# A change to a kernel

A Trainium2 kernel in Tile for eight cores. Each change is traced through the code before it is run; then its result is given, and at the end why.

## The inputs

From the reference program:

~~~python
kernel_name = 'mk_prb_d1_jaxref_r8_18aa20'
~~~

The reference program's inputs, by name, type and shape, before any split over the cores:

~~~text
L0_attn_x: bfloat16 [2, 1024, 256]
L0_attn_wq_down: bfloat16 [256, 192]
L0_attn_wq_nope: bfloat16 [192, 2048]
L0_attn_wq_rope: bfloat16 [192, 1024]
L0_attn_wkv_down: bfloat16 [256, 64]
L0_attn_wv_up: bfloat16 [64, 3072]
L0_attn_wk_nope: bfloat16 [64, 2048]
L0_attn_wk_rope: bfloat16 [64, 1024]
L0_attn_wo: bfloat16 [3072, 256]
L0_ffn_gate_w: bfloat16 [32, 256]
L0_ffn_w_gate_proj: bfloat16 [32, 96, 256]
L0_ffn_w_up_proj: bfloat16 [32, 96, 256]
L0_ffn_w_down_proj: bfloat16 [32, 256, 96]
~~~

## The kernel

This version passes the check below.

~~~python
import numpy as np
import ml_dtypes
import concourse.bass as bass
import concourse.tile as tile
from concourse import mybir
from concourse.kernels.custom_comms.mesh import tile_mesh_allgather_device, tile_mesh_alltoall_device
BF = mybir.dt.bfloat16
F32 = mybir.dt.float32
ACT = mybir.ActivationFunctionType
ALU = mybir.AluOpType
AX = mybir.AxisListType
ET = mybir.EngineType
G4 = ("core_b", "hbm")
CORES = [list(range(8))]
def input_shard_spec():
    return {
        "L0_attn_x": ("core_a", None, None),
        "L0_attn_wq_nope": (None, G4),
        "L0_attn_wq_rope": (None, G4),
        "L0_attn_wv_up": (None, G4),
        "L0_attn_wk_nope": (None, G4),
        "L0_attn_wk_rope": (None, G4),
        "L0_attn_wo": (G4, None),
        "L0_ffn_w_gate_proj": (G4, None, None),
        "L0_ffn_w_up_proj": (G4, None, None),
        "L0_ffn_w_down_proj": (G4, None, None),
    }
def _tables():
    inv = 1.0 / 10000.0 ** (np.arange(0, 64, 2, dtype=np.float32) / np.float32(64))
    fr = np.outer(np.arange(1024, dtype=np.float32), inv).astype(np.float32)
    c = np.cos(fr).T
    s = np.sin(fr).T
    cos = np.concatenate([c, c, c, c], 0)
    sin = np.concatenate([-s, s, -s, s], 0)
    return cos.astype(ml_dtypes.bfloat16), sin.astype(ml_dtypes.bfloat16)
def _consts():
    k = np.zeros((128, 288), np.float32)
    k[:, 0:128] = np.eye(128)
    k[:, 128:256] = 0.25 * np.eye(128)
    for r in range(8):
        for p in range(16):
            k[r * 16 + p, 256 + (r // 4) * 16 + p] = 1.0
    return k.astype(ml_dtypes.bfloat16)
def kernel(tc, ins, outs):
    nc = tc.nc
    out = outs[0]
    x = ins["L0_attn_x"]
    SCALE = 1.0 / 192.0**0.5
    RLO, RHI = 1e-30, 1e25
    cos_np, sin_np = _tables()
    cos_d = nc.inline_tensor(cos_np, name="ropecos")
    sin_d = nc.inline_tensor(sin_np, name="ropesin")
    k_d = nc.inline_tensor(_consts(), name="kconsts")
    with (
        tc.tile_pool(name="cst", bufs=1) as cp,
        tc.tile_pool(name="wrk", bufs=3) as wp,
        tc.tile_pool(name="pss", bufs=2, space=bass.MemoryType.PSUM) as psS,
        tc.tile_pool(name="psa", bufs=2, space=bass.MemoryType.PSUM) as psA,
        tc.tile_pool(name="psb", bufs=2, space=bass.MemoryType.PSUM) as psB,
        nc.allow_non_contiguous_dma(reason="weight layouts"),
    ):
        def big():
            return psS.tile([128, 1024], F32, name="s")
        def pa(dt=F32):
            return psA.tile([128, 512 if dt == F32 else 1024], dt, name="a")
        def pb(dt=F32):
            return psB.tile([128, 512 if dt == F32 else 1024], dt, name="b")
        xs = cp.tile([128, 8, 256], BF, name="xs")
        xv = x[0].rearrange("(j p) c -> p j c", p=128)
        nc.sync.dma_start(out=xs[:, 0:4, :], in_=xv[:, 0:4, :])
        nc.sync.dma_start(out=xs[:, 4:8, :], in_=xv[:, 4:8, :])
        kc = cp.tile([128, 288], BF, name="kc")
        nc.scalar.dma_start(out=kc[:], in_=k_d[:, :])
        ident = kc[:, 0:128]
        qident = kc[:, 128:256]
        sel = kc[:, 256:288]
        wqd = cp.tile([128, 2, 192], BF, name="wqd")
        nc.scalar.dma_start(out=wqd[:], in_=ins["L0_attn_wq_down"].rearrange("(h c) r -> c h r", c=128))
        wkn = cp.tile([64, 512], BF, name="wkn")
        nc.gpsimd.dma_start(out=wkn[:], in_=ins["L0_attn_wk_nope"][:, :])
        gw = cp.tile([32, 256], BF, name="gw")
        nc.gpsimd.dma_start(out=gw[:], in_=ins["L0_ffn_gate_w"][:, :])
        wqn = cp.tile([96, 2, 512], BF, name="wqn")
        nc.scalar.dma_start(out=wqn[:], in_=ins["L0_attn_wq_nope"].rearrange("(h r) n -> r h n", r=96))
        wg = cp.tile([128, 6, 256], BF, name="wg")
        wu = cp.tile([128, 6, 256], BF, name="wu")
        nc.sync.dma_start(out=wg[:], in_=ins["L0_ffn_w_gate_proj"].rearrange("e i c -> (e i) c").rearrange("(p k) c -> p k c", k=6))
        wqr = cp.tile([96, 2, 256], BF, name="wqr")
        nc.sync.dma_start(out=wqr[:], in_=ins["L0_attn_wq_rope"].rearrange("(h r) n -> r h n", r=96))
        wkvd = cp.tile([128, 2, 2, 64], BF, name="wkvd")
        nc.sync.dma_start(out=wkvd[:, :, 0, :], in_=ins["L0_attn_wkv_down"].rearrange("(h c) r -> c h r", c=128))
        wkr = cp.tile([64, 256], BF, name="wkr")
        nc.gpsimd.dma_start(out=wkr[:], in_=ins["L0_attn_wk_rope"][:, :])
        nc.sync.dma_start(out=wu[:], in_=ins["L0_ffn_w_up_proj"].rearrange("e i c -> (e i) c").rearrange("(p k) c -> p k c", k=6))
        cosT = cp.tile([128, 1024], BF, name="cosT")
        sinT = cp.tile([128, 1024], BF, name="sinT")
        nc.sync.dma_start(out=cosT[:], in_=cos_d[:, :])
        nc.sync.dma_start(out=sinT[:], in_=sin_d[:, :])
        wd = cp.tile([128, 2, 8, 96], BF, name="wd")
        for hh in range(2):
            nc.sync.dma_start(out=wd[:, hh, :, :], in_=ins["L0_ffn_w_down_proj"][:, hh * 128:(hh + 1) * 128, :].rearrange("e c i -> c e i"))
        wvu = cp.tile([64, 768], BF, name="wvu")
        nc.gpsimd.dma_start(out=wvu[:], in_=ins["L0_attn_wv_up"][:, :])
        wo = cp.tile([96, 8, 256], BF, name="wo")
        nc.sync.dma_start(out=wo[:], in_=ins["L0_attn_wo"].rearrange("(n d) c -> d n c", d=96))
        eps = cp.tile([128, 8], F32, name="eps")
        nc.gpsimd.memset(eps[:], 1e-5)
        mhalf = cp.tile([128, 8], F32, name="mhalf")
        nc.gpsimd.memset(mhalf[:], -0.5)
        va = cp.tile([128, 8, 65], BF, name="va")
        nc.gpsimd.memset(va[:, :, 64:65], 1.0)
        pid = nc.vector.partition_id()
        loc0 = nc.vector.snap((pid % 4) * 8)
        st = cp.tile([128, 8, 6], F32, name="st")
        mv = cp.tile([128, 8, 2], F32, name="mv")
        rstd = cp.tile([128, 8], F32, name="rstd")
        nbias = cp.tile([128, 8], F32, name="nbias")
        xn = cp.tile([128, 8, 256], BF, name="xn")
        xnT = cp.tile([128, 2, 1024], BF, name="xnT")
        wqdT = cp.tile([96, 2, 256], BF, name="wqdT")
        gwT = cp.tile([128, 2, 32], BF, name="gwT")
        wknT = cp.tile([128, 4, 64], BF, name="wknT")
        chT = cp.tile([128, 4, 256], BF, name="chT")
        bq = cp.tile([128, 2, 2, 2, 64], BF, name="bq")
        wqrP = cp.tile([128, 2, 256], BF, name="wqrP")
        wkrP = cp.tile([64, 4, 2, 32], BF, name="wkrP")
        wkrS = cp.tile([64, 2, 2, 32], BF, name="wkrS")
        wqrS = cp.tile([128, 2, 128], BF, name="wqrS")
        wgT = cp.tile([128, 6, 2, 2, 128], BF, name="wgT")
        wgTf = wgT[:].rearrange("p a b k e -> p (a b k) e")
        wdT = cp.tile([128, 6, 256], BF, name="wdT")
        wvT = cp.tile([96, 2, 4, 64], BF, name="wvT")
        wvo = cp.tile([128, 2, 256], BF, name="wvo")
        latT = cp.tile([128, 1024], BF, name="latT")
        KT = cp.tile([128, 4, 1024], BF, name="KT")
        QT = cp.tile([128, 4, 1024], BF, name="QT")
        hT = cp.tile([128, 6, 1024], BF, name="hT")
        wexp = cp.tile([128, 1024], BF, name="wexp")
        vcopy = lambda o, i: nc.vector.tensor_copy(out=o, in_=i)
        acopy = lambda o, i: nc.scalar.copy(o, i)
        with tc.manual_schedule(engines={ET.PE, ET.Activation, ET.Pool, ET.DVE}):
            def bn(j):
                nc.vector.bn_stats(out=st[:, j, :], in_=xs[:, j, :])
            def ag(j):
                nc.vector.bn_aggr(out=mv[:, j, :], in_=st[:, j, :])
            def rs_(hf):
                sl = slice(4 * hf, 4 * hf + 4)
                nc.gpsimd.tensor_tensor(out=rstd[:, sl], in0=mv[:, sl, 1], in1=eps[:, sl], op=ALU.add)
                nc.gpsimd.tensor_tensor(out=rstd[:, sl], in0=rstd[:, sl], in1=mhalf[:, sl], op=ALU.pow)
            def xtrans(hf, ev):
                pt = pa(BF)
                for ch in range(2):
                    for jj in range(4):
                        nc.tensor.transpose(pt[:, ch * 512 + jj * 128: ch * 512 + (jj + 1) * 128], xn[:, 4 * hf + jj, ch * 128:(ch + 1) * 128], ident)
                ev(xnT[:, :, hf * 512:(hf + 1) * 512], pt[:].rearrange("p (a b) -> p a b", a=2))
            blocks = [(w, ch, k) for k in range(6) for w in range(2) for ch in range(2)]
            def wtrans(n0, ev):
                pt = pb(BF)
                for n in range(8):
                    w, ch, k = blocks[n0 + n]
                    nc.tensor.transpose(pt[:, n * 128:(n + 1) * 128], (wg, wu)[w][:, k, ch * 128:(ch + 1) * 128], ident)
                ev(wgTf[:, n0:n0 + 8, :], pt[:].rearrange("p (a b) -> p a b", a=8))
            def wdtrans(k0, nk, ev):
                pt = pb(BF)
                for k in range(nk):
                    for hh in range(2):
                        nc.tensor.transpose(pt[:, k * 256 + hh * 128:k * 256 + (hh + 1) * 128], wd[:, hh, :, :].rearrange("p e (i k) -> p (e i) k", k=6)[:, :, k0 + k], ident)
                ev(wdT[:, k0:k0 + nk, :], pt[:, 0:nk * 256].rearrange("p (a b) -> p a b", a=nk))
            junk = cp.tile([128, 512], BF, name="junk")
            nc.vector.memset(junk[:], 0.0)
            pj = big()
            for i in range(9):
                nc.tensor.matmul(pj[:, 0:512], junk[:, 0:128], junk[:], start=True, stop=True)
            bn(0)
            bn(1)
            for j in range(2, 8):
                ag(j - 2)
                bn(j)
                if j == 5:
                    rs_(0)
            ag(6)
            ag(7)
            rs_(1)
            nc.gpsimd.tensor_copy(out=wkvd[:, :, 1, :], in_=wkvd[:, :, 0, :])
            for j in range(2):
                wv_ = wkr[:].rearrange("p (h f j) -> p h f j", h=4, j=2)[:, :, :, j]
                nc.gpsimd.tensor_copy(out=wkrP[:, :, j, :], in_=wv_)
                nc.gpsimd.tensor_copy(out=wkrS[:, :, 1 - j, :], in_=wv_[:, 0:2, :])
            ptw = pb(BF)
            for ch in range(2):
                for q in range(2):
                    nc.tensor.transpose(ptw[0:96, (q * 2 + ch) * 128:(q * 2 + ch + 1) * 128], wqd[:, ch, q * 96:(q + 1) * 96], ident)
            acopy(wqdT[:].rearrange("p a b -> p (a b)"), ptw[0:96, 0:512])
            ptn = pa(BF)
            for h in range(4):
                nc.tensor.transpose(ptn[:, h * 64: (h + 1) * 64], wkn[:, h * 128:(h + 1) * 128], ident[0:64, 0:64])
            for ch in range(2):
                nc.tensor.transpose(ptn[:, 256 + ch * 32: 256 + ch * 32 + 32], gw[:, ch * 128:(ch + 1) * 128], ident[0:32, 0:32])
            acopy(wknT[:].rearrange("p a b -> p (a b)"), ptn[:, 0:256])
            acopy(gwT[:].rearrange("p a b -> p (a b)"), ptn[:, 256:320])
            for hf in range(2):
                for j in range(4 * hf, 4 * hf + 4):
                    nc.vector.tensor_scalar(xn[:, j, :], xs[:, j, :], mv[:, j, 0:1], rstd[:, j:j + 1], ALU.subtract, ALU.mult)
            pc = big()
            for h in range(4):
                for q in range(2):
                    nc.tensor.matmul(pc[:, h * 256:(h + 1) * 256], wqn[:, q, h * 128:(h + 1) * 128], wqdT[:, q, :], start=q == 0, stop=q == 1)
            acopy(chT[:], pc[:].rearrange("p (a b) -> p a b", a=4))
            xtrans(0, acopy)
            xtrans(1, vcopy)
            pr = pb()
            for ch in range(2):
                for q in range(2):
                    nc.tensor.matmul(pr[:, ch * 256:(ch + 1) * 256], wqdT[:, q, ch * 128:(ch + 1) * 128], wqr[:, q, :], start=q == 0, stop=q == 1)
            for j in range(2):
                acopy(wqrP[:].rearrange("p a (h j f) -> p (a h) j f", h=4, j=2)[:, :, j, :],
                      pr[:].rearrange("p (ah f j) -> p ah f j", ah=8, j=2)[:, :, :, j])
                vcopy(wqrS[:].rearrange("p a (h j f) -> p a h j f", h=2, j=2)[:, :, :, 1 - j, :],
                      pr[:].rearrange("p (a h f j) -> p a h f j", a=2, h=4, j=2)[:, :, 0:2, :, j])
        with tc.manual_schedule(engines={ET.Pool}):
            pb_ = pa()
            for h in range(4):
                for ch in range(2):
                    o = ch * 256 + (h // 2) * 128 + (1 - h % 2) * 64
                    nc.tensor.matmul(pb_[:, o:o + 64], chT[:, h, ch * 128:(ch + 1) * 128], wknT[:, h, :], start=True, stop=True)
            def unit(u):
                J, k = 1 - u // 6, u % 6
                js = slice(J * 512, (J + 1) * 512)
                pg = pa()
                pu = pb()
                for ch in range(2):
                    nc.tensor.matmul(pg[:], wgT[:, k, 0, ch, :], xnT[:, ch, js], start=ch == 0, stop=ch == 1)
                for ch in range(2):
                    nc.tensor.matmul(pu[:], wgT[:, k, 1, ch, :], xnT[:, ch, js], start=ch == 0, stop=ch == 1)
                th = wp.tile([128, 512], F32, name="th", bufs=3)
                sg = wp.tile([128, 512], BF, name="sg", bufs=3)
                uw = wp.tile([128, 512], BF, name="uw", bufs=8)
                nc.scalar.activation(th[:], pg[:], ACT.Tanh, scale=0.5)
                nc.vector.scalar_tensor_tensor(out=sg[:], in0=th[:], scalar=1.0, in1=pg[:], op0=ALU.add, op1=ALU.mult)
                nc.vector.tensor_tensor(out=uw[:], in0=pu[:], in1=sg[:], op=ALU.mult)
                (nc.vector if u > 9 else nc.gpsimd).tensor_tensor(out=hT[:, k, js], in0=uw[:], in1=wexp[:, js], op=ALU.mult)
            pk = big()
            pl = pa()
            for J in range(2):
                for ch in range(2):
                    nc.tensor.matmul(pk[:, J * 512:(J + 1) * 512], wkvd[:, ch, :, :].rearrange("p a b -> p (a b)"), xnT[:, ch, J * 512:(J + 1) * 512], start=ch == 0, stop=ch == 1)
            for j in range(8):
                for ch in range(2):
                    nc.tensor.matmul(pl[:, j * 32:(j + 1) * 32], xnT[:, ch, j * 128:(j + 1) * 128], gwT[:, ch, :], start=ch == 0, stop=ch == 1)
            wtrans(0, acopy)
            lg = cp.tile([128, 8, 32], F32, name="lg")
            vcopy(lg[:].rearrange("p a b -> p (a b)"), pl[:, 0:256])
            acopy(latT[:], pk[:])
            acopy(bq[:].rearrange("p a b c d -> p (a b c d)"), pb_[:])
            ropes = {}
            def rope_start(which, pair, t2eng=None):
                pp = big()
                for J in range(2):
                    o = pp[:, J * 512:(J + 1) * 512]
                    if which == "k":
                        nc.tensor.matmul(o, wkrP[:, 2 * pair:2 * pair + 2, :, :].rearrange("p a b c -> p (a b c)"), latT[0:64, J * 512:(J + 1) * 512], start=True, stop=True)
                    else:
                        for ch in range(2):
                            nc.tensor.matmul(o, wqrP[:, ch, pair * 128:(pair + 1) * 128], xnT[:, ch, J * 512:(J + 1) * 512], start=ch == 0, stop=ch == 1)
                raw = wp.tile([128, 1024], BF, name="raw")
                acopy(raw[:], pp[:])
                sw = wp.tile([128, 1024], BF, name="sw")
                for a in range(4 if pair else 0):
                    b = a ^ 1
                    nc.sync.dma_start(out=sw[b * 32:(b + 1) * 32, :], in_=raw[a * 32:(a + 1) * 32, :])
                t2 = wp.tile([128, 1024], BF, name="t2")
                ropes[which, pair] = (raw, sw, t2)
            def rope_sw(which):
                pp = big()
                for J in range(2):
                    o = pp[:, J * 512:(J + 1) * 512]
                    if which == "k":
                        nc.tensor.matmul(o, wkrS[:].rearrange("p a b c -> p (a b c)"), latT[0:64, J * 512:(J + 1) * 512], start=True, stop=True)
                    else:
                        for ch in range(2):
                            nc.tensor.matmul(o, wqrS[:, ch, :], xnT[:, ch, J * 512:(J + 1) * 512], start=ch == 0, stop=ch == 1)
                raw, sw, t2 = ropes[which, 0]
                ropes[which, 0] = (raw, pp, t2)
            def rope_t2(which, pair, eng):
                raw, sw, t2 = ropes[which, pair]
                eng.tensor_tensor(out=t2[:], in0=sw[:], in1=sinT[:], op=ALU.mult)
            def rope_mul(which, pair):
                raw, sw, t2 = ropes[which, pair]
                t1 = wp.tile([128, 1024], BF, name="t1")
                nc.vector.tensor_tensor(out=t1[:], in0=raw[:], in1=cosT[:], op=ALU.mult)
                ropes[which, pair] = (t1, sw, t2)
            def rope_end(which, pair):
                dst = KT if which == "k" else QT
                t1, sw, t2 = ropes[which, pair]
                for q in range(2):
                    s = slice(q * 64, (q + 1) * 64)
                    nc.vector.tensor_tensor(out=dst[s, 2 * pair + q, :], in0=t1[s, :], in1=t2[s, :], op=ALU.add)
            def qabs(pair):
                pp = big()
                for J in range(2):
                    for ch in range(2):
                        nc.tensor.matmul(pp[:, J * 512:(J + 1) * 512], bq[:, ch, pair, :, :].rearrange("p a b -> p (a b)"), xnT[:, ch, J * 512:(J + 1) * 512], start=ch == 0, stop=ch == 1)
                acopy(QT[64:128, 2 * pair, :], pp[64:128, :])
                acopy(QT[0:64, 2 * pair + 1, :], pp[0:64, :])
            def latcopy(h, eng):
                lo = 64 if h % 2 == 0 else 0
                eng.tensor_copy(out=KT[lo:lo + 64, h, :], in_=latT[lo:lo + 64, :])
            top = cp.tile([128, 8, 8], F32, name="top")
            for j in range(8):
                nc.vector.max(out=top[:, j, :], in_=lg[:, j, :])
            lgl = cp.tile([128, 8, 8], F32, name="lgl")
            vcopy(lgl[:], lg[:, :, bass.ds(loc0, 8)])
            dt_ = cp.tile([128, 8, 16], F32, name="dt_")
            mx = top[:, :, 0:1].broadcast_to([128, 8, 8])
            nc.vector.tensor_tensor(out=dt_[:, :, 0:8], in0=top[:], in1=mx, op=ALU.subtract)
            nc.vector.tensor_tensor(out=dt_[:, :, 8:16], in0=lgl[:], in1=mx, op=ALU.subtract)
            ex = cp.tile([128, 8, 16], F32, name="ex")
            nc.scalar.activation(ex[:], dt_[:], ACT.Exp)
            rope_start("q", 0)
            rope_sw("q")
            msk = cp.tile([128, 8, 8], F32, name="msk")
            nc.vector.tensor_tensor(out=msk[:], in0=lgl[:], in1=top[:, :, 7:8].broadcast_to([128, 8, 8]), op=ALU.is_ge)
            latcopy(0, nc.vector)
            sm = cp.tile([128, 8], F32, name="sm")
            nc.vector.tensor_reduce(out=sm[:], in_=ex[:, :, 0:8], axis=AX.X, op=ALU.add)
            nc.vector.tensor_tensor(out=msk[:], in0=msk[:], in1=ex[:, :, 8:16], op=ALU.mult)
            nc.vector.reciprocal(out=sm[:], in_=sm[:])
            latcopy(1, nc.gpsimd)
            latcopy(2, nc.gpsimd)
            latcopy(3, nc.gpsimd)
            nc.vector.scalar_tensor_tensor(out=msk[:], in0=msk[:], scalar=0.5, in1=sm[:].unsqueeze(2).broadcast_to([128, 8, 8]), op0=ALU.mult, op1=ALU.mult)
            wrep = cp.tile([128, 64, 16], BF, name="wrep")
            vcopy(wrep[:], msk[:].rearrange("p a b -> p (a b)").unsqueeze(2).broadcast_to([128, 64, 16]))
            wtrans(8, acopy)
            rope_t2("q", 0, nc.vector)
            rope_mul("q", 0)
            rope_start("k", 0)
            pt = pa(BF)
            for j in range(8):
                nc.tensor.transpose(pt[:, j * 128:(j + 1) * 128], wrep[:, j * 8:(j + 1) * 8, :].rearrange("p a b -> p (a b)"), ident)
            acopy(wexp[:], pt[:])
            rope_sw("k")
            rope_t2("k", 0, nc.vector)
            wtrans(16, acopy)
            rope_mul("k", 0)
            qabs(0)
            rope_end("k", 0)
            pv = pa()
            for i in range(8):
                for ch in range(2):
                    nc.tensor.matmul(pv[:, i * 64:(i + 1) * 64], xnT[:, ch, i * 128:(i + 1) * 128], wkvd[:, ch, 0, :], start=ch == 0, stop=ch == 1)
            acopy(va[:, :, 0:64], pv[:].rearrange("p (a b) -> p a b", a=8))
            groups = {
                "B": [[(0, 0), (1, 256), (2, 512), (3, 768)]],
                "J": [[(0, 0), (1, 512)], [(2, 0), (3, 512)], [(4, 0), (5, 512), (7, 896)], [(6, 0)]],
            }
            T0 = {"A": 0, "B": 256, "J": 512}
            TN = {"A": 2, "B": 2, "J": 4}
            loc = {}
            pcs = {}
            ctxn = {}
            cT = {}
            po = {}
            part = {}
            rsall = cp.tile([128, 32], F32, name="rsall")
            rscol = {"J": 0, "B": 16, "A": 24}
            def mask(P, off):
                nc.gpsimd.affine_select(out=P[:, off:off + 128], in_=P[:, off:off + 128], pattern=[[1, 128]], compare_op=ALU.is_ge, fill=0.0, base=0, channel_multiplier=-1)
            def smm(ps, blk, h, i, off):
                t0 = max(T0[blk], 128 * i)
                w = T0[blk] + 128 * TN[blk] - t0
                nc.tensor.matmul(ps[:, off:off + w], KT[:, h, i * 128:(i + 1) * 128], QT[:, h, t0:t0 + w], start=True, stop=True)
                return t0, off + w
            def scores(blk, h, g):
                ps = big()
                P = wp.tile([128, 1024], BF, name="P", bufs=12)
                tot = 0
                for i, off in groups[blk][g]:
                    t0, e = smm(ps, blk, h, i, off)
                    loc[blk, h, i] = (P, off, t0)
                    tot = max(tot, e)
                nc.scalar.activation(P[:, 0:tot], ps[:, 0:tot], ACT.Exp, scale=SCALE)
                for i, off in groups[blk][g]:
                    if 128 * i >= T0[blk]:
                        mask(P, off)
            def scoresA(pair):
                ps = big()
                P = wp.tile([128, 1024], BF, name="P", bufs=12)
                for q in range(2):
                    for i, off in ((0, q * 512), (1, q * 512 + 256)):
                        t0, e = smm(ps, "A", 2 * pair + q, i, off)
                        loc["A", 2 * pair + q, i] = (P, off, t0)
                nc.scalar.activation(P[:].rearrange("p (q s) -> p q s", q=2)[:, :, 0:384], ps[:].rearrange("p (q s) -> p q s", q=2)[:, :, 0:384], ACT.Exp, scale=SCALE)
                for q in range(2):
                    mask(P, q * 512)
                    mask(P, q * 512 + 256)
            def pvmm(blk, h, jjs):
                if (blk, h) not in pcs:
                    pcs[blk, h] = pa()
                pc = pcs[blk, h]
                for jj in jjs:
                    j = T0[blk] // 128 + jj
                    for i in range(j + 1):
                        P, off, t0 = loc[blk, h, i]
                        o = off + 128 * j - t0
                        nc.tensor.matmul(pc[:, jj * 65:jj * 65 + 65], P[:, o:o + 128], va[:, i, :], start=i == 0, stop=i == j)
            def norm(blk, h):
                n = TN[blk]
                if blk not in ctxn:
                    ctxn[blk] = cp.tile([128, n, 256], BF, name="ctxn" + blk)
                    cT[blk] = cp.tile([128, 2, n * 128], BF, name="cT" + blk)
                pcv = pcs[blk, h][:, 0:n * 65].rearrange("p (a b) -> p a b", a=n)
                c0 = rscol[blk] + h * n
                rs = rsall[:, c0:c0 + n]
                nc.vector.reciprocal(out=rs, in_=pcv[:, :, 64])
                nc.vector.tensor_tensor(out=ctxn[blk][:, :, h * 64:(h + 1) * 64], in0=pcv[:, :, 0:64], in1=rs.unsqueeze(2).broadcast_to([128, n, 64]), op=ALU.mult)
            def ctxT(blk, pair):
                n = TN[blk]
                pt = pa(BF)
                for jj in range(n):
                    nc.tensor.transpose(pt[:, jj * 128:(jj + 1) * 128], ctxn[blk][:, jj, pair * 128:(pair + 1) * 128], ident)
                vcopy(cT[blk][:, pair, :], pt[:, 0:n * 128])
            def tailA():
                pc = big()
                pcv = pc[:].rearrange("p (h j b) -> p h j b", h=4, j=2)
                rs = rsall[:, 24:32].rearrange("p (h j) -> p h j", h=4)
                ctxn["A"] = cp.tile([128, 2, 256], BF, name="ctxnA")
                cT["A"] = cp.tile([128, 2, 256], BF, name="cTA")
                cv = ctxn["A"][:].rearrange("p j (h c) -> p h j c", h=4)
                for hp in range(2):
                    for h in (2 * hp, 2 * hp + 1):
                        for j in range(2):
                            for i in range(j + 1):
                                P, off, t0 = loc["A", h, i]
                                o = off + 128 * j - t0
                                nc.tensor.matmul(pcv[:, h, j, 0:65], P[:, o:o + 128], va[:, i, :], start=i == 0, stop=i == j)
                    sl = slice(2 * hp, 2 * hp + 2)
                    nc.vector.reciprocal(out=rs[:, sl, :], in_=pcv[:, sl, :, 64])
                    nc.vector.tensor_tensor(out=cv[:, sl, :, :], in0=pcv[:, sl, :, 0:64], in1=rs[:, sl, :].unsqueeze(3).broadcast_to([128, 2, 2, 64]), op=ALU.mult)
                okr = cp.tile([128, 32], F32, name="okr")
                okn = cp.tile([128, 1], F32, name="okn")
                part["A"] = cp.tile([128, 516], BF, name="partA")
                nc.vector.tensor_scalar(okr[:], rsall[:], RLO, None, ALU.is_ge)
                nc.vector.scalar_tensor_tensor(out=okr[:], in0=rsall[:], scalar=RHI, in1=okr[:], op0=ALU.is_le, op1=ALU.mult)
                nc.vector.tensor_reduce(out=okn[:], in_=okr[:], axis=AX.X, op=ALU.add)
                nc.vector.tensor_scalar(part["A"][:, 512:516], okn[:].broadcast_to([128, 4]), -1.0, 32.0, ALU.mult, ALU.add)
                pt = pa(BF)
                for hp in range(2):
                    for jj in range(2):
                        nc.tensor.transpose(pt[:, hp * 256 + jj * 128:hp * 256 + (jj + 1) * 128], ctxn["A"][:, jj, hp * 128:(hp + 1) * 128], ident)
                    vcopy(cT["A"][:, hp, :], pt[:, hp * 256:(hp + 1) * 256])
            def down(blk, jp):
                po[blk, jp] = pb()
                t0 = T0[blk] // 128 + 2 * jp
                nc.tensor.matmul(po[blk, jp][:], qident, xs[:, t0:t0 + 2, :].rearrange("p a b -> p (a b)"), start=True, stop=False)
                for q in range(2):
                    for k in range(6):
                        nc.tensor.matmul(po[blk, jp][:, q * 256:(q + 1) * 256], hT[:, k, (t0 + q) * 128:(t0 + q + 1) * 128], wdT[:, k, :], start=False, stop=False)
            def proj(blk, pair):
                for jj in range(TN[blk]):
                    nc.tensor.matmul(po[blk, jj // 2][:, (jj % 2) * 256:(jj % 2 + 1) * 256], cT[blk][:, pair, jj * 128:(jj + 1) * 128], wvo[:, pair, :], start=False, stop=pair == 1 and jj % 2 == 1)
            def evac(blk):
                n = TN[blk]
                if blk not in part:
                    part[blk] = cp.tile([128, n * 256], BF, name="part" + blk)
                if n == 4:
                    acopy(part[blk][:, 0:512], po[blk, 0][:])
                    vcopy(part[blk][:, 512:1024], po[blk, 1][:])
                else:
                    acopy(part[blk][:, 0:256], po[blk, 0][:, 0:256])
                    vcopy(part[blk][:, 256:512], po[blk, 0][:, 256:512])
            got = {}
            red = {}
            every = {}
            XW = {"J": 1024, "B": 512, "A": 516}
            def send(blk):
                if blk not in got:
                    got[blk] = cp.tile([128, XW[blk]], BF, name="got" + blk)
                tile_mesh_alltoall_device(tc, got[blk][:], part[blk][:], "R (S p) f -> S (R p) f", replica_groups=CORES, stream=blk)
            def reduce(blk):
                n = TN[blk]
                xw = XW[blk]
                if blk not in red:
                    red[blk] = cp.tile([32, xw], BF, name="red" + blk)
                    every[blk] = cp.tile([128, 2, xw], BF, name="every" + blk)
                hw = n * 128
                for q in range(2):
                    e = xw if q else hw
                    ps = pa()
                    nc.tensor.matmul(ps[0:32, 0:e - q * hw], sel, got[blk][:, q * hw:e], start=True, stop=True)
                    (vcopy if q else acopy)(red[blk][:, q * hw:e], ps[0:32, 0:e - q * hw])
                tile_mesh_allgather_device(tc, every[blk][:], red[blk][:], "R (b p) f -> S (R p) b f", {"b": 2}, replica_groups=CORES, stream=blk)
                for b in range(2):
                    (nc.scalar if b and blk == "A" else nc.sync).dma_start(out=out[b, T0[blk]:T0[blk] + 128 * n, :].rearrange("(j p) c -> p j c", p=128), in_=every[blk][:, b, 0:n * 256].rearrange("p (j c) -> p j c", j=n))
            def exact_attention():
                Qf = QT[:].rearrange("p h t -> p (h t)")
                Kf = KT[:].rearrange("p h t -> p (h t)")
                with tc.For_i(0, 4, 1) as h:
                    for j in range(8):
                        blk = "A" if j < 2 else "B" if j < 4 else "J"
                        jj = j - T0[blk] // 128
                        w = 128 * (j + 1)
                        ps = big()
                        for s0 in range(0, w, 512):
                            e = min(w, s0 + 512)
                            nc.tensor.matmul(ps[:, s0:e], Qf[:, bass.ds(h * 1024 + j * 128, 128)], Kf[:, bass.ds(h * 1024 + s0, e - s0)], start=True, stop=True)
                        sc = wp.tile([128, 1024], F32, name="sc", bufs=2)
                        vcopy(sc[:, 0:w], ps[:, 0:w])
                        nc.gpsimd.affine_select(out=sc[:, j * 128:w], in_=sc[:, j * 128:w], pattern=[[-1, 128]], compare_op=ALU.is_ge, fill=-3.4e38, base=0, channel_multiplier=1)
                        mx_ = wp.tile([128, 1], F32, name="mx_")
                        nc.vector.tensor_reduce(out=mx_[:], in_=sc[:, 0:w], axis=AX.X, op=ALU.max)
                        nc.vector.tensor_scalar(sc[:, 0:w], sc[:, 0:w], mx_[:], None, ALU.subtract)
                        P = wp.tile([128, 1024], BF, name="P", bufs=12)
                        nc.scalar.activation(P[:, 0:w], sc[:, 0:w], ACT.Exp, scale=SCALE)
                        pt = pa(BF)
                        for i in range(j + 1):
                            nc.tensor.transpose(pt[:, i * 128:(i + 1) * 128], P[:, i * 128:(i + 1) * 128], ident)
                        PT = wp.tile([128, 1024], BF, name="P", bufs=12)
                        vcopy(PT[:, 0:w], pt[:, 0:w])
                        pc = pa()
                        for i in range(j + 1):
                            nc.tensor.matmul(pc[:, 0:65], PT[:, i * 128:(i + 1) * 128], va[:, i, :], start=i == 0, stop=i == j)
                        ri = wp.tile([128, 1], F32, name="ri")
                        nc.vector.reciprocal(out=ri[:], in_=pc[:, 64:65])
                        nc.vector.tensor_scalar(ctxn[blk][:, jj, bass.ds(h * 64, 64)], pc[:, 0:64], ri[:], None, ALU.mult)
                for blk in ("J", "B", "A"):
                    ctxT(blk, 0)
                    ctxT(blk, 1)
                    for jp in range(TN[blk] // 2):
                        down(blk, jp)
                    proj(blk, 0)
                    proj(blk, 1)
                    evac(blk)
                    send(blk)
                    reduce(blk)
            def wvprep1():
                pt = pb(BF)
                for h in range(4):
                    for q in range(2):
                        nc.tensor.transpose(pt[0:96, (q * 4 + h) * 64:(q * 4 + h + 1) * 64], wvu[:, h * 192 + q * 96:h * 192 + (q + 1) * 96], ident[0:64, 0:64])
                vcopy(wvT[:].rearrange("p q h l -> p (q h l)"), pt[0:96, 0:512])
            def wvprep2():
                pw = pa()
                for h in range(4):
                    for q in range(2):
                        nc.tensor.matmul(pw[(h % 2) * 64:(h % 2) * 64 + 64, (h // 2) * 256:(h // 2 + 1) * 256], wvT[:, q, h, :], wo[:, 2 * h + q, :], start=q == 0, stop=q == 1)
                acopy(wvo[:].rearrange("p a b -> p (a b)"), pw[:])
            rope_end("q", 0)
            wvprep1()
            wdtrans(0, 4, acopy)
            fill = {
                (0, 1): [lambda: rope_start("q", 1), lambda: rope_t2("q", 1, nc.gpsimd)],
                (0, 2): [lambda: rope_mul("q", 1)],
                (0, 3): [lambda: rope_start("k", 1), lambda: rope_t2("k", 1, nc.gpsimd)],
                (1, 0): [lambda: rope_mul("k", 1), lambda: wdtrans(4, 2, acopy)],
                (1, 1): [lambda: qabs(1)],
                (1, 2): [lambda: rope_end("q", 1)],
                (1, 3): [lambda: rope_end("k", 1)],
                (2, 1): [wvprep2],
            }
            fu = {(0, 0): 0, (0, 1): 1, (0, 2): 2, (0, 3): 3, (1, 0): 4, (1, 2): 5, (1, 3): 6, (2, 0): 7, (2, 2): 8, (2, 3): 9, (3, 0): 10, (3, 2): 11}
            for h in range(4):
                for g in range(4):
                    scores("J", h, g)
                    if h > 0 and g == 1:
                        pvmm("J", h - 1, [0, 1])
                    if h > 0 and g == 2:
                        pvmm("J", h - 1, [2, 3])
                        norm("J", h - 1)
                    for f in fill.get((h, g), []):
                        f()
                    if (h, g) in fu:
                        unit(fu[h, g])
                if h == 2:
                    ctxT("J", 0)
            scores("B", 0, 0)
            pvmm("J", 3, [0, 1])
            scores("B", 1, 0)
            pvmm("J", 3, [2, 3])
            norm("J", 3)
            down("J", 0)
            scores("B", 2, 0)
            down("J", 1)
            ctxT("J", 1)
            proj("J", 0)
            scores("B", 3, 0)
            proj("J", 1)
            evac("J")
            send("J")
            for h in range(4):
                if h % 2 == 0:
                    scoresA(h // 2)
                pvmm("B", h, [0, 1])
                norm("B", h)
            ctxT("B", 0)
            ctxT("B", 1)
            reduce("J")
            tailA()
            down("B", 0)
            proj("B", 0)
            proj("B", 1)
            evac("B")
            send("B")
            down("A", 0)
            proj("A", 0)
            proj("A", 1)
            evac("A")
            send("A")
            reduce("B")
            reduce("A")
        ones = cp.tile([128, 1], BF, name="ones")
        nc.gpsimd.memset(ones[:], 1.0)
        pf = pb()
        nc.tensor.matmul(pf[0:1, 0:2], ones[:], every["A"][:, :, 512], start=True, stop=True)
        bad = cp.tile([1, 1], mybir.dt.int32, name="bad")
        badf = cp.tile([1, 1], F32, name="badf")
        nc.vector.tensor_reduce(out=badf[:], in_=pf[0:1, 0:2], axis=AX.X, op=ALU.add)
        vcopy(bad[:], badf[:])
        nbad = nc.values_load(bad[:], skip_runtime_bounds_check_because="only compared with zero, never used as an address")
        with tc.If(nbad > 0):
            exact_attention()
~~~

## The check

Each version is built for the chip and then run in the instruction-level simulator with its race detector on. The run must end, and the outputs must be finite and agree with the reference within bounds. A version can fail by a data race, a semaphore race, a deadlock, NaN or inf, wrong values, a read of memory that it has not written, or a refusal by the build. The simulator fills memory that was never written with NaN and refuses most reads of bytes that still belong to an earlier tile. Tile gives a tile its slot at its first write; tiles of one tag take their slots in the order in which the code first writes them, while other ready work may be reordered; a deadlock over slots is found when the kernel is built.

## Change 1, to the kernel above

~~~diff
--- before.py
+++ after.py
@@ -217,7 +217,7 @@
                       pr[:].rearrange("p (ah f j) -> p ah f j", ah=8, j=2)[:, :, :, j])
                 vcopy(wqrS[:].rearrange("p a (h j f) -> p a h j f", h=2, j=2)[:, :, :, 1 - j, :],
                       pr[:].rearrange("p (a h f j) -> p a h f j", a=2, h=4, j=2)[:, :, 0:2, :, j])
-        with tc.manual_schedule(engines={ET.Pool}):
+        with tc.manual_schedule(engines={ET.Pool, ET.DVE}):
             pb_ = pa()
             for h in range(4):
                 for ch in range(2):
@@ -456,9 +456,11 @@
                 for q in range(2):
                     for k in range(6):
                         nc.tensor.matmul(po[blk, jp][:, q * 256:(q + 1) * 256], hT[:, k, (t0 + q) * 128:(t0 + q + 1) * 128], wdT[:, k, :], start=False, stop=False)
-            def proj(blk, pair):
-                for jj in range(TN[blk]):
-                    nc.tensor.matmul(po[blk, jj // 2][:, (jj % 2) * 256:(jj % 2 + 1) * 256], cT[blk][:, pair, jj * 128:(jj + 1) * 128], wvo[:, pair, :], start=False, stop=pair == 1 and jj % 2 == 1)
+            def proj(blk, jp):
+                for pair in range(2):
+                    for q in range(2):
+                        jj = 2 * jp + q
+                        nc.tensor.matmul(po[blk, jp][:, q * 256:(q + 1) * 256], cT[blk][:, pair, jj * 128:(jj + 1) * 128], wvo[:, pair, :], start=False, stop=pair == 1 and q == 1)
             def evac(blk):
                 n = TN[blk]
                 if blk not in part:
@@ -528,8 +530,7 @@
                     ctxT(blk, 1)
                     for jp in range(TN[blk] // 2):
                         down(blk, jp)
-                    proj(blk, 0)
-                    proj(blk, 1)
+                        proj(blk, jp)
                     evac(blk)
                     send(blk)
                     reduce(blk)
@@ -573,37 +574,35 @@
                         unit(fu[h, g])
                 if h == 2:
                     ctxT("J", 0)
-            scores("B", 0, 0)
+            scoresA(0)
             pvmm("J", 3, [0, 1])
-            scores("B", 1, 0)
+            scoresA(1)
             pvmm("J", 3, [2, 3])
             norm("J", 3)
+            scores("B", 0, 0)
+            scores("B", 1, 0)
+            tailA()
+            scores("B", 2, 0)
+            ctxT("J", 1)
+            scores("B", 3, 0)
+            for h in range(4):
+                pvmm("B", h, [0, 1])
+                norm("B", h)
             down("J", 0)
-            scores("B", 2, 0)
+            proj("J", 0)
             down("J", 1)
-            ctxT("J", 1)
-            proj("J", 0)
-            scores("B", 3, 0)
             proj("J", 1)
             evac("J")
             send("J")
-            for h in range(4):
-                if h % 2 == 0:
-                    scoresA(h // 2)
-                pvmm("B", h, [0, 1])
-                norm("B", h)
             ctxT("B", 0)
             ctxT("B", 1)
-            reduce("J")
-            tailA()
             down("B", 0)
             proj("B", 0)
-            proj("B", 1)
             evac("B")
             send("B")
+            reduce("J")
             down("A", 0)
             proj("A", 0)
-            proj("A", 1)
             evac("A")
             send("A")
             reduce("B")
~~~

### Trace

1. The hunks, in order.
 - `tc.manual_schedule(engines={ET.Pool, ET.DVE})`: the second block's VectorE stream now follows code order too.
 - `proj(blk, jp)`: the argument becomes the PSUM tile index. The loops run over pair and q and touch `po`, `cT` and `wvo`.
 - `exact_attention`: `proj(blk, jp)` follows each `down(blk, jp)`.
 - The tail is reordered. `scoresA(0)` and `scoresA(1)` come first, `tailA()` moves between `scores("B", 1, 0)` and `scores("B", 2, 0)`, and the B `pvmm`/`norm` loop comes after it. J's down/proj/evac/send follow, then B, then `reduce("J")`, then A. Tags "s", "a", "b" and "P" are touched, with `rsall`, `ctxn`, `cT` and `part`.

2. Does the fixed VectorE order create a cycle? Code order respects data dependencies, so only a slot whose release is written after its next demand could block.
 - In tag "s", `rope_start("q", 0)` takes one tile, released by `acopy(raw[:], pp[:])`. `rope_sw("q")` takes another, held until `rope_t2("q", 0, nc.vector)`. The next "s" tile is in `rope_start("k", 0)`, written after that. For k, `rope_t2("k", 0, nc.vector)` also precedes `qabs(0)`.
 - In tag "a", `pb_` and `pl` are both held at the start. `vcopy(lg...)` and `acopy(bq...)` release them before the next `pa`, which is in the `wexp` transpose.
 - In `unit`, `pg` and `pu` are both consumed by its own VectorE lines. No such cycle appears.

3. Does `proj` still cover the same matmuls? For J, jp=0: pair 0 gives jj 0, 1 and pair 1 gives jj 0, 1. For jp=1 it is jj 2, 3 for each pair. Columns are `q * 256`, the old `(jj % 2) * 256`. For A and B, jp=0 covers jj 0, 1. That is 8 matmuls for J and 4 for each other block, as before.
 All use `start=False`. The sole `start=True` is `qident` in `down`, which writes all 512 columns of the bank first. As the Trainium skill's page on PSUM says, a matmul with `first_mm` clears the bits of its bank and quadrants, and later ones add where the bit is set. Accumulation is intact.

4. Is `cT` complete when `proj` reads it? `proj("J", 0)` reads pairs 0 and 1. `ctxT("J", 0)` ran at h == 2, and the new `ctxT("J", 1)` follows `norm("J", 3)` and precedes `down("J", 0)`.
 There is one thing to check: pair 0 at h == 2 needs heads 0 and 1, and `norm("J", 1)` ran at (2, 2). For B, `ctxT("B", 0)` and `ctxT("B", 1)` come before `proj("B", 0)`. For A, `tailA` writes `cT["A"]` itself. All are written.

5. Slots in the tail. The "s" order is A0, A1, B0, B1, `tailA`'s `pc`, B2, B3, with two slots. `pc` can take A or B score slots once their exponentials have read them, and it is released by `tailA`'s own reciprocal and multiply.
 Tag "P" has 12 slots. Live at worst are J head 3's four, A's two and B's four, which is 10. Tag "b" holds `po["J", 0]` and `po["J", 1]` until `evac("J")`, which precedes `down("B", 0)`. Tag "a" has `pcs["J", 3]`, released by `norm("J", 3)`, then `tailA`'s `pt`, then `ctxT`'s, then the B heads one by one. No deadlock is visible here.

6. What does the moved `tailA` read? It has `nc.vector.tensor_scalar(okr[:], rsall[:], RLO, None, ALU.is_ge)`, which takes all 32 columns of `rsall`. Who has written each column by then? `rscol = {"J": 0, "B": 16, "A": 24}` and `c0 = rscol[blk] + h * n`.
 - J: n=4, h=0..3 gives columns 0-3, 4-7, 8-11 and 12-15. The last is `norm("J", 3)`, before `tailA`. Written.
 - A: `rs = rsall[:, 24:32]`, written by the two reciprocals inside `tailA`, hp=0 for 24-27 and hp=1 for 28-31. Written.
 - B: n=2 gives 16-17, 18-19, 20-21 and 22-23, written only by `norm("B", h)`.

7. Where is `norm("B", h)` now? In the loop after `scores("B", 3, 0)`, so after `tailA()` in code. Before the change that loop preceded `tailA()`.
 Could Tile move the norms ahead? The read is traced first and the write later, so the tracked edge makes the norm's reciprocal wait for the read. The VectorE stream is also held in code order by the new `ET.DVE`. So columns 16-23 are read before any write, on every schedule.

8. Might those bytes have been initialised otherwise? `rsall = cp.tile([128, 32], F32, name="rsall")` has no memset, and no other line writes columns 16-23 before that point. Pool `cst` has `bufs=1` and the name is used once, so no earlier tile of that tag leaves values. The bytes are 128 partitions × 8 fp32 never written, filled with NaN.

9. What follows the read? The second line, `scalar=RHI, in1=okr[:], op0=ALU.is_le`, reads the same columns again. If comparisons with NaN give 0, `okr` has 24 ones and 8 zeros, `okn` is 24, and `part["A"][:, 512:516]` becomes 32 − 24 = 8.
 Then `nbad > 0` holds and `exact_attention()` runs, recomputing every block. So if the NaN read went unnoticed, the output could still come out right; the values themselves need not differ. The check, however, fails a read of memory not written, and that read happens well before any send.

10. Remaining places. `evac("A")` finds `part["A"]` already made at 516 columns and fills 0-511. `send("B")` before `reduce("J")` uses separate `got` and `part` tiles and separate streams; the bodies of the mesh functions are not printed, so their ordering cannot be traced here. `scoresA` reads `KT` and `QT` of all heads, complete since the fills at (1, 2) and (1, 3). No operand type, engine or shape is new.

11. Weighing. The certain fault is the full-width `rsall[:]` read in `tailA` while columns 16-23 are still unwritten, met on every schedule before the collectives. It is likely reported as an unwritten read; its NaN is the alternative label, and a run rescued by the fallback is a lesser possibility. The forecast is failure by the unwritten read.

Verdict before the run: it reads memory that it has not written, or goes out of bounds (chance of passing: 8 in 100).

### Result

The version read memory that it had not written, or went out of bounds.

~~~text
concourse.bass_interp.WorkerFailure: Worker process crashed during simulation: 1 (exit code 1), 2 (exit code 1), 3 (exit code 1), 4 (exit code 1), 5 (exit code 1), 6 (exit code 1), 7 (exit code 1), 8 (exit code 1)
Worker 1 raised RuntimeError: Attempt to read data for sbuf tensor rsall_440 (id: 63) accessed memory that's partially uninitialized
(The other workers' errors are in this exception's `raised`, and on stderr.)
~~~

## Trying a fix

Steps 6 to 8 found it: `rsall_440` is `rsall`, and its unwritten part is columns 16-23, missing when `tailA` reads all 32. The `okr` count has to follow every `norm("B", h)` and precede `send("A")`; filling the columns instead would leave B's row sums unchecked.

~~~diff
--- before.py
+++ after.py
@@ -438,4 +438,10 @@
                     nc.vector.reciprocal(out=rs[:, sl, :], in_=pcv[:, sl, :, 64])
                     nc.vector.tensor_tensor(out=cv[:, sl, :, :], in0=pcv[:, sl, :, 0:64], in1=rs[:, sl, :].unsqueeze(3).broadcast_to([128, 2, 2, 64]), op=ALU.mult)
+                pt = pa(BF)
+                for hp in range(2):
+                    for jj in range(2):
+                        nc.tensor.transpose(pt[:, hp * 256 + jj * 128:hp * 256 + (jj + 1) * 128], ctxn["A"][:, jj, hp * 128:(hp + 1) * 128], ident)
+                    vcopy(cT["A"][:, hp, :], pt[:, hp * 256:(hp + 1) * 256])
+            def okcount():
                 okr = cp.tile([128, 32], F32, name="okr")
                 okn = cp.tile([128, 1], F32, name="okn")
@@ -445,9 +451,4 @@
                 nc.vector.tensor_reduce(out=okn[:], in_=okr[:], axis=AX.X, op=ALU.add)
                 nc.vector.tensor_scalar(part["A"][:, 512:516], okn[:].broadcast_to([128, 4]), -1.0, 32.0, ALU.mult, ALU.add)
-                pt = pa(BF)
-                for hp in range(2):
-                    for jj in range(2):
-                        nc.tensor.transpose(pt[:, hp * 256 + jj * 128:hp * 256 + (jj + 1) * 128], ctxn["A"][:, jj, hp * 128:(hp + 1) * 128], ident)
-                    vcopy(cT["A"][:, hp, :], pt[:, hp * 256:(hp + 1) * 256])
             def down(blk, jp):
                 po[blk, jp] = pb()
@@ -597,4 +598,5 @@
             ctxT("B", 0)
             ctxT("B", 1)
+            okcount()
             down("B", 0)
             proj("B", 0)
~~~

At `okcount()` the J, A and B reciprocals have written all 32 columns, and the tracked edges order the count after them. `evac("A")` still finds the 516-column `part["A"]`, with 512-515 filled before `send("A")`. No tile or operand is added, so the space total stands. The remaining risk is a fault hidden behind the early read, most likely in sending B before `reduce("J")`, whose mesh bodies are not printed. A pass is the likelier outcome. Chance of passing: 88 in 100.

The patched version passed the check.

The run confirms that the count, placed after the last `norm("B", h)`, meets no unwritten column, and that no hidden fault showed; the patched version was not run on a chip. The patch cures the fault and keeps the new tail order. It gives up only the early count inside `tailA`. With VectorE in code order the count now precedes `evac("J")` no longer but still `evac("B")`; just before `evac("A")` would serve as well.

## Why change 1 failed

The rule comes from the message: a VectorE read of never-written SBUF bytes, as here, is refused. In the passing kernel the loop over the B norms stood before `tailA()`, and that code order protected the whole-tile read.

What a chip would read there is not known (not run). By the code, the guard's decision for B would then rest on bytes that are not B's sums: `exact_attention()` could run needlessly, or bad B sums could go unnoticed.

The trace in hindsight. The forecast was right, and by the true cause. Steps 6 to 8 decided it, and their column counts hold when recounted, as does 32 − 24 = 8 in step 9. Step 9's branch, where comparisons with NaN give 0 and the fallback runs, is a guess that no run shows, because the read is refused first. Step 10 left the mesh functions' bodies open; the failing run does not settle them, but the patched version keeps the same order of sends and reduces and passed. The result settles step 11's doubt between an unwritten read and NaN.

To carry over. When a block is moved earlier, or a writer later, list every column of any shared tile it reads whole and check that each writer still precedes it, including writers that belong to other blocks' loops.
